# A change to a kernel

A Trainium2 kernel in raw Bass. Each change is traced through the code before it is run; then its result is given, and at the end why.

## The inputs

From the reference program:

~~~python
kernel_name = 'mk_xattn_ffn_d2_seqx_r8_77e9d5'
~~~

The reference program's inputs, by name, type and shape:

~~~text
x: float32 [4, 256, 256]
itok_BxS_13_99985: int32 [4, 256]
ctx_2048: float32 [4, 256, 256]
L0_ffn_weight: bfloat16 [256, 256]
L1_xattn_Wq: float32 [256, 256]
L1_xattn_bq: float32 [256]
L1_xattn_Wkv: float32 [256, 512]
L1_xattn_bkv: float32 [512]
L1_xattn_Wp: float32 [256, 256]
L1_xattn_bp: float32 [256]
L1_ffn_weight: float32 [256, 256]
L1_ffn_bias: float32 [256]
~~~

## The kernel

This version passes the check below. Parts that the changes do not touch are left out, as marked.

~~~python
from contextlib import ExitStack
import concourse.bass as bass
from concourse import mybir
P = 128
F32 = mybir.dt.float32
BF16 = mybir.dt.bfloat16
I16 = mybir.dt.int16
I32 = mybir.dt.int32
F16 = mybir.dt.float16
ALU = mybir.AluOpType
ACT = mybir.ActivationFunctionType
AX = mybir.AxisListType
EPS = 1e-5
ROUND = 1.5 * 2.0 ** 23
E4M3_MAX = 448.0
E4M3_MIN_NORMAL = 2.0 ** -6
E4M3_ROUND = 1.5 * 2.0 ** 20
LN255 = 5.541263545158426
VOCAB = 12500
FIRST_MAINS = 5
EARLY_NORMS = 3
ROOT_GROUPS = ((0, 1), (1, 3), (3, 5), (5, 7), (7, 8))
QT_BY_DVE = (5, 7)
KEY_PARTS = (7, 10)
KV_FIRST = 5
PARTS = 3
PAIRS = 4
WEIGH_LAG = 6
HALF_UNIT = 2.0 ** 24
DIVIDE_AT = 8
def build(nc, x, tok, ctx_in, w8, wq, bq, wkv, bkv, wp, bp, wt, bt, scratch, out):
    T = x.shape[0] * x.shape[1]
    D = x.shape[2]
    NT = T // P
    NK = ctx_in.shape[0] * ctx_in.shape[1]
    KT = NK // P
    E = ctx_in.shape[0]
    C = D // P
    H = 16
    HD = D // H
    NP = H // 2
    PER = VOCAB // E
    SCALE = 1.0 / HD ** 0.5
# ... lines 44 to 48 left out
    with ExitStack() as st:
        def sb(name, shape, dt=F32):
            return st.enter_context(nc.sbuf_tensor(name, shape, dt))
        def sem(name):
            return st.enter_context(nc.semaphore(name))
# ... lines 54 to 86 left out
        ctxT = sb("ctxT", [P, C, NK])
        wkv_s = sb("wkv_s", [P, C, 2 * D])
# ... lines 89 to 92 left out
        bkv_b = sb("bkv_b", [P, 2 * D])
# ... lines 94 to 102 left out
        kv = sb("kv", [P, KT, 2 * D])
        kmax = sb("kmax", [P, KT, H])
        kscale = sb("kscale", [P, KT, H])
        kinv = sb("kinv", [P, KT, H])
        kq = sb("kq", [P, KT, H, HD])
        krest = sb("krest", [P, KT, H, HD])
        ksplit = sb("ksplit", [P, KT * H, 4, HD], BF16)
# ... lines 110 to 147 left out
        G = 2
        NG = NT // G
# ... lines 150 to 167 left out
        linv = sb("linv", [P, H])
        att = krest[:, :, :, :].rearrange("p t h d -> p t (h d)")
        attT = sb("attT", [P, 2, 2 * C, P])
        x4 = vq
        ps = st.enter_context(nc.psum_tensor("ps", [P, 8, 512], F32))
        TRB = [4, 5]
        KVB = [6, 7]
        NS = 3
        PV_BANKS = [6, 7, 6]
        ld_ctx = [sem("ld_ctx0"), sem("ld_ctx1")]
        ld_tok, ld_wkv, ld_bkv = sem("ld_tok"), sem("ld_wkv"), sem("ld_bkv")
        ld_w8, ld_wt, ld_wq, ld_wp, ld_b = sem("ld_w8"), sem("ld_wt"), sem("ld_wq"), sem("ld_wp"), sem("ld_b")
        gathered = [sem(f"gathered{t}") for t in range(NT)]
        stored = sem("stored")
        consts, idents = sem("consts"), sem("idents")
# ... lines 183 to 186 left out
        sched_ready, extra_ready = sem("sched_ready"), sem("extra_ready")
        ctxT_full, ctxT_ready = sem("ctxT_full"), sem("ctxT_ready")
        kv_full, kv_ready = sem("kv_full"), sem("kv_ready")
        wide_full, wide_used = sem("wide_full"), sem("wide_used")
        w_ready = sem("w_ready")
        sums1_ready, rstd_ready, h_ready, h_late = sem("sums1_ready"), sem("rstd_ready"), sem("h_ready"), sem("h_late")
        sums2_ready, rstd2, h2_ready = sem("sums2_ready"), sem("rstd2"), sem("h2_ready")
        sums3_ready, rstd3, h3_ready = sem("sums3_ready"), sem("rstd3"), sem("h3_ready")
        sums4_ready, rstd4, h4_ready = sem("sums4_ready"), sem("rstd4"), sem("h4_ready")
        hT_full, hT_ready, z_full = sem("hT_full"), sem("hT_ready"), sem("z_full")
        gates_ready, gu_ready, guT_full, guT_ready = sem("gates_ready"), sem("gu_ready"), sem("guT_full"), sem("guT_ready")
        y_full, y_added = sem("y_full"), sem("y_added")
        kround, kd_ready, krest1 = sem("kround"), sem("kd_ready"), sem("krest1")
        khi, kmid, klo = sem("khi"), sem("kmid"), sem("klo")
        keys_turned = [sem(f"keys_turned{r}") for r in range(KT)]
        vmax_ready, vdiag_ready, vn_ready, vals_ready = sem("vmax_ready"), sem("vdiag_ready"), sem("vn_ready"), sem("vals_ready")
        scaled_wp = sem("scaled_wp")
        hmax_ready, hinv_ready, hdiv_ready = sem("hmax_ready"), sem("hinv_ready"), sem("hdiv_ready")
        h8_ready, h8T_full, h8T_ready = sem("h8_ready"), sem("h8T_full"), sem("h8T_ready")
# ... lines 206 to 215 left out
        def pair_turned(eng, t, w):
            eng.wait_ge(turned[w % PAIRS], t * (16 * (NP // PAIRS)) + 16 * (w // PAIRS + 1))
        def prob_of(w):
            return (prob_low if w % PAIRS < 2 else prob_high)[:, w % 2, :]
        def before(t, u, d=1):
            return (t, u - d) if u >= d else (t - 1, u - d + H)
        def count(t, u):
            return t * H + (u + 1)
        def first_tile(t):
            return t == 0
        def score_buffer(k, u):
            return (k * H + u) % NS
        def score_banks(k, u):
            first = 2 * score_buffer(k, u)
            return ps[:, first:first + 2, :].rearrange("p a n -> p (a n)")
        def tiles(engine, body):
            for t in range(NT):
                body(t, t % NS)
        job_list = [("main", t) for t in range(FIRST_MAINS)] + [("extra", e) for e in range(1, E)]
        job_list += [("main", t) for t in range(FIRST_MAINS, NT)]
        JOBS = len(job_list)
        def sums_step(t):
            return FIRST_MAINS + E + t // 2
        def wait_h(eng, t):
            if t < EARLY_NORMS:
                eng.wait_ge(h_ready, t + 1)
            else:
                eng.wait_ge(h_late, t - EARLY_NORMS + 1)
        def tiles_at(step):
            return [t for t in range(NT) if sums_step(t) == step]
        TURN_BANKS = [4, 5, 2, 3]
        PRODUCT_BANKS = [0, 1, 6, 7]
        block = st.enter_context(nc.Block())
        @block.sync
        def _(sp):
# ... lines 251 to 257 left out
            for b_s, b in ((bq_b, bq), (bp_b, bp), (bt_b, bt)):
                sp.dma_start(b_s[:, :], b.partition_broadcast(P)).then_inc(ld_b, 16)
            sp.wait_ge(consts, 6)
            sp.wait_ge(klo, 1)
            for r in range(KT):
                sp.dma_start_transpose(keysT[:, :, r * P:(r + 1) * P],
                                       ksplit[:, r * H:(r + 1) * H, :, :].rearrange("p a s d -> p (a s d)")).then_inc(
                                           keys_turned[r], 16)
            def attention(t, k):
                for w in range(NP):
                    sp.wait_ge(exp_done, count(t, 2 * w + 1))
                    if not (first_tile(t) and w < PAIRS):
                        sp.wait_ge(pv_done, count(*before(t, 2 * w + 1, 2 * PAIRS)))
                    sp.dma_start_transpose(probT[:, w % PAIRS, :, :], prob_of(w)).then_inc(turned[w % PAIRS], 16)
# ... lines 272 to 274 left out
        def _(pool):
            n = [0]
            def step(ins):
                n[0] += 1
                ins.then_inc(pool_done, 1)
                pool.wait_ge(pool_done, n[0])
            g = nc.gpsimd
            g.memset(identf[:, :], 0.0).then_inc(consts, 1)
            g.memset(identb[:, :], 0.0).then_inc(consts, 1)
            g.memset(onesf[:, :], 1.0).then_inc(consts, 1)
            g.memset(half[:, :], -0.5).then_inc(consts, 1)
            g.memset(ln255[:, :], LN255).then_inc(consts, 1)
            pool.wait_ge(consts, 5)
            for m in (identf, identb):
                g.affine_select(out=m[:, :], in_=m[:, :], compare_op=ALU.not_equal, fill=1.0, base=0,
# ... lines 290 to 294 left out
            g.iota(id_parts_i[:, :, 1, :], [[1, NT], [0, NT]], base=0, channel_multiplier=0).then_inc(rowid_ready, 1)
            g.iota(rowid_i[:, 0, :], [[P, NT]], base=0, channel_multiplier=1).then_inc(rowid_ready, 1)
            g.iota(rowid_i[:, 1, :], [[P, NT]], base=0, channel_multiplier=0).then_inc(rowid_ready, 1)
            pool.wait_ge(rowid_ready, 5)
            g.tensor_copy(id_parts[:, :, :, :], id_parts_i[:, :, :, :]).then_inc(rowid_ready, 1)
            g.tensor_copy(rowid[:, :, :], rowid_i[:, :, :]).then_inc(rowid_ready, 1)
            def gather(t):
                g.indirect_dma_start(xs[:, t, :], None, x_rows,
                                     bass.IndirectOffsetOnAxis(ap=token_of[:, t:t + 1], axis=0)).then_inc(gathered[t], 16)
            def inverse_root(lo, hi, signal=None):
                step(g.tensor_scalar(vareps[:, lo:hi], mv[:, lo:hi, 1], EPS, None, ALU.add))
                root = g.tensor_tensor(rstd[:, lo:hi], vareps[:, lo:hi], half[:, 0:hi - lo], ALU.pow)
                if signal is None:
                    step(root)
                else:
                    root.then_inc(signal, 1)
            def first_root(lo, hi):
                pool.wait_ge(sums1_ready, hi)
                if lo < EARLY_NORMS:
                    inverse_root(lo, hi, rstd_ready)
                    return
                inverse_root(lo, hi)
                for t in range(lo, hi):
                    root = g.tensor_scalar(nmr[:, t:t + 1], mv[:, t, 0:1], rstd[:, t:t + 1], -1.0, ALU.mult, ALU.mult)
                root.then_inc(rstd_ready, 1)
            pool.wait_ge(token_ready, 1)
            for t in range(3):
                gather(t)
            for k, (lo, hi) in enumerate(ROOT_GROUPS):
                first_root(lo, hi)
                for t in range(2 * k + 3, min(2 * k + 5, NT)):
                    gather(t)
            for t in range(NT):
                wait_h(pool, t)
            pool.wait_ge(sched_ready, 1)
            for e in range(E - 1):
                b = pool.value_load(start_tile[0:1, e:e + 1], min_val=0, max_val=NT - 1)
                g.tensor_copy(extra_h[:, e, :], hs[:, b, :]).then_inc(extra_ready, 1)
                g.tensor_copy(extra_mask[:, e:e + 1], extra[:, e, b].unsqueeze(1)).then_inc(extra_ready, 1)
            g.memset(ksplit[:, :, PARTS, :], 0.0).then_inc(consts, 1)
            k3 = krest[:, :, :, :].rearrange("p r h d -> p (r h) d")
            pool.wait_ge(kround, 2)
            g.tensor_tensor(krest[:, :, :, :], kq[:, :, :, :],
                            kscale[:, :, :].unsqueeze(3).broadcast_to([P, KT, H, HD]), ALU.mult).then_inc(kd_ready, 1)
            pool.wait_ge(khi, 2)
            g.tensor_tensor(k3, k3, ksplit[:, :, 0, :], ALU.subtract).then_inc(krest1, 1)
            for t in range(0, NT, 2):
                pool.wait_ge(sums2_ready, t + 2)
                inverse_root(t, t + 2)
                for i in range(t, t + 2):
                    g.tensor_scalar(nmr[:, i:i + 1], mv[:, i, 0:1], rstd[:, i:i + 1], -1.0,
                                    ALU.mult, ALU.mult).then_inc(rstd2, 1)
            pool.wait_ge(kmid, 2)
            g.tensor_tensor(ksplit[:, :, 2, :], k3, ksplit[:, :, 1, :], ALU.subtract).then_inc(klo, 1)
            pool.wait_ge(wide_used, 5)
            g.tensor_tensor(vq[:, :, :], kv[:, :, D:2 * D],
                            vinv[:, :].unsqueeze(1).broadcast_to([P, KT, D]), ALU.mult).then_inc(vn_ready, 1)
            for k in range(2):
                pool.wait_ge(sums3_ready, k + 1)
                inverse_root(k * NT // 2, (k + 1) * NT // 2, rstd3)
            def exp_bias(t, u):
                pool.wait_ge(max_ready, count(t, u))
                if not (first_tile(t) and u < 4):
                    pool.wait_ge(exp_done, count(*before(t, u, 4)))
                slot = slice(u % 4, u % 4 + 1)
                g.tensor_scalar(ebias[:, slot], nmax[:, slot], qcur[:, u:u + 1], LN255,
                                ALU.mult, ALU.add).then_inc(bias_ready, 1)
            def attention(t, k):
                if not first_tile(t):
                    pool.wait_ge(bias_ready, t * H)
                g.tensor_copy(qcur[:, :], qscale[:, t, :]).then_inc(qcur_ready, 1)
                pool.wait_ge(qcur_ready, t + 1)
                for u in range(H):
                    exp_bias(t, u)
                    if u == H // 2:
                        g.tensor_tensor(xs[:, t, :], xs[:, t, :], bp_b[:, :], ALU.add).then_inc(x3b_ready, 1)
            pool.wait_ge(ld_b, 48)
            pool.wait_ge(qinv_ready, 2)
            tiles(pool, attention)
            def fourth_root(g2):
                pool.wait_ge(sums4_ready, g2 + 1)
                inverse_root(G * g2, G * g2 + G, rstd4)
            def scatter_output(g2):
                pool.wait_ge(x4_ready, g2 + 1)
                for t in range(G * g2, G * g2 + G):
                    g.indirect_dma_start(out_rows, bass.IndirectOffsetOnAxis(ap=token_of[:, t:t + 1], axis=0),
                                         x4[:, t, :], None).then_inc(stored, 16)
# ... lines 382 to 400 left out
            def copy_hT(j):
                act.wait_ge(hT_full, j + 1)
                if j >= 2:
                    act.wait_ge(z_full, j - 1)
                a.copy(hT[:, j % 2, 0:C, :], ps[:, TRB[0], 0:D].rearrange("p (c q) -> p c q", c=C)).then_inc(hT_ready, 1)
            def gates(j):
                act.wait_ge(z_full, j + 1)
                if j >= 2:
                    act.wait_ge(gu_ready, j - 1)
                a.activation(sig[:, j % 2, :], ps[:, j % 2, 0:D], ACT.Sigmoid).then_inc(gates_ready, 1)
                a.activation(square[:, j % 2, :], ps[:, j % 2, 0:D], ACT.Square).then_inc(gates_ready, 1)
            def copy_guT(j):
                act.wait_ge(guT_full, j + 1)
                if j >= 2:
                    act.wait_ge(y_full, j - 1)
                a.copy(guT[:, j % 2, :, :], ps[:, TRB[1], 0:D].rearrange("p (c q) -> p c q", c=C)).then_inc(guT_ready, 1)
            def first_norm(t):
                act.wait_ge(rstd_ready, [k for k, (lo, hi) in enumerate(ROOT_GROUPS) if lo <= t < hi][0] + 1)
                a.activation(hs[:, t, :], xs[:, t, :], ACT.Identity, bias=nmr[:, t:t + 1],
                             scale=rstd[:, t:t + 1]).then_inc(h_late, 1)
            def second_norm(t):
                act.wait_ge(rstd2, t + 1)
                a.activation(hs[:, t, :], xs[:, t, :], ACT.Identity, bias=nmr[:, t:t + 1],
                             scale=rstd[:, t:t + 1]).then_inc(h2_ready, 1)
            def key_parts(s):
                k3 = krest[:, :, :, :].rearrange("p r h d -> p (r h) d")
                for i, (need, done) in enumerate(((kd_ready, khi), (krest1, kmid))):
                    if s - KEY_PARTS[i] in (0, 1):
                        rows = slice((s - KEY_PARTS[i]) * KT * H // 2, (s - KEY_PARTS[i] + 1) * KT * H // 2)
                        act.wait_ge(need, 1)
                        a.copy(ksplit[:, rows, i, :], k3[:, rows, :]).then_inc(done, 1)
# ... lines 432 to 451 left out
            def copy_h8(g):
                act.wait_ge(h8T_full, g + 1)
                if g >= 2:
                    act.wait_ge(o8_full, g - 1)
                a.copy(h8T[:, g % 2, :, :].rearrange("p c q -> p (c q)"),
                       ps[:, 6 + g % 2, :].bitcast(BF16)[:, 0:G * D]).then_inc(h8T_ready, 1)
            def scale_o8(g):
                act.wait_ge(o8_full, g + 1)
                if g >= 2:
                    act.wait_ge(x2_ready, g - 1)
                a.activation(o8[:, g % 2, :], ps[:, g % 2, :], ACT.Copy, scale=sab[:, 0:1]).then_inc(o8_ready, 1)
# ... lines 463 to 467 left out
            def copy_group(g, full, dst, bank, free_after, signal):
                act.wait_ge(full, g + 1)
                if g >= 2:
                    act.wait_ge(free_after, g - 1)
                a.copy(dst[:, g % 2, :, :].rearrange("p c q -> p (c q)"), ps[:, bank, :]).then_inc(signal, 1)
# ... lines 473 to 484 left out
            def head_exp(t, k, u):
                w = u // 2
                act.wait_ge(bias_ready, count(t, u))
                if u % 2 == 0 and not (first_tile(t) and w < PAIRS):
                    pair_turned(act, *((t, w - PAIRS) if w >= PAIRS else (t - 1, w - PAIRS + NP)))
                a.activation(prob_of(w)[:, (u % 2) * NK:(u % 2 + 1) * NK], score_banks(k, u), ACT.Exp,
                             bias=ebias[:, u % 4:u % 4 + 1], scale=qscale[:, t, u:u + 1],
                             accum_out=lsum[:, t, u:u + 1]).then_inc(exp_done, 1)
            def attention(t, k):
                for u in range(H):
                    head_exp(t, k, u)
            tiles(act, attention)
            def copy_att(g):
                copy_group(g, attT_full, attT, TURN_BANKS[g], proj_full, attT_ready)
            def copy_h4(g):
                copy_group(g, h4T_full, hT, TURN_BANKS[g], tern_full, h4T_ready)
# ... lines 501 to 509 left out
        def _(dve):
            v = nc.vector
            n = [0]
            def step(ins):
                n[0] += 1
                ins.then_inc(dve_done, 1)
                dve.wait_ge(dve_done, n[0])
# ... lines 517 to 557 left out
            v.tensor_scalar(start_tile[:, :], start_tile[:, :], P.bit_length() - 1, None,
                            ALU.arith_shift_right).then_inc(sched_ready, 1)
            wide_uses = [0]
            def wide_wait():
                wide_uses[0] += 1
                dve.wait_ge(wide_full, wide_uses[0])
            def wide_free(ins):
                ins.then_inc(wide_used, 1)
                dve.wait_ge(wide_used, wide_uses[0])
            def fp8_round(t, e, q, signal):
                step(v.tensor_scalar(e.bitcast(I32), t.bitcast(I32), 0x7F800000, None, ALU.bitwise_and))
                step(v.tensor_scalar(e, e, E4M3_MIN_NORMAL, E4M3_ROUND, ALU.max, ALU.mult))
                step(v.tensor_tensor(t, t, e, ALU.add))
                v.tensor_tensor(q, t, e, ALU.subtract).then_inc(signal, 1)
            def weights(r):
                if r == 0:
                    dve.wait_ge(ld_w8, 16)
                    v.tensor_reduce(wamax[:, :], w8_s[:, :, :], AX.XY, ALU.max,
                                    apply_absolute_value=True).then_inc(w_ready, 1)
                if r == 1:
                    wide_wait()
                    wide_free(v.tensor_reduce(w1[:, 0:1], ps[0:1, 5, 0:P], AX.X, ALU.max))
                    v.tensor_scalar(w1[:, 1:2], w1[:, 0:1], 1.0 / E4M3_MAX, 1e-12, ALU.mult, ALU.max).then_inc(w_ready, 1)
                if r == 3:
                    wide_wait()
                    wide_free(v.tensor_copy(w8scale[:, :], ps[:, 5, 0:1]))
                    step(v.reciprocal(w8inv[:, :], w8scale[:, :]))
                    step(v.tensor_scalar(w8t[:, :], w8_s[:, :, :].rearrange("p c n -> p (c n)"), w8inv[:, 0:1], None, ALU.mult))
                    fp8_round(w8t[:, :], w8e[:, :], w8q[:, :, :].rearrange("p c n -> p (c n)"), w_ready)
                if r == KT - 1:
                    wide_wait()
                    wide_free(v.tensor_copy(w8T[:, :, :].rearrange("p c n -> p (c n)"),
                                            ps[:, 7, :].bitcast(BF16)[:, 0:C * D]))
            def add_kv(r):
                dve.wait_ge(kv_full, r + 1)
                v.tensor_tensor(kv[:, r, :], ps[:, KVB[r % 2], :], bkv_b[:, :], ALU.add).then_inc(kv_ready, 1)
            def first_sums(t):
                dve.wait_ge(gathered[t], 16)
                step(v.bn_stats(stats[:, t, :], xs[:, t, :]))
                v.bn_aggr(mv[:, t, :], stats[:, t, :]).then_inc(sums1_ready, 1)
            def first_norm(t):
                dve.wait_ge(rstd_ready, 1 if t == 0 else 2)
                v.tensor_scalar(hs[:, t, :], xs[:, t, :], mv[:, t, 0:1], rstd[:, t:t + 1],
                                ALU.subtract, ALU.mult).then_inc(h_ready, 1)
            weights(0)
            dve.wait_ge(ld_bkv, 16)
            add_kv(0)
            add_kv(1)
            first_sums(0)
            weights(1)
            add_kv(2)
            first_sums(1)
            first_norm(0)
            add_kv(3)
            first_sums(2)
            weights(3)
            first_norm(1)
            first_norm(2)
            add_kv(4)
            kk = kv[:, :, 0:D].rearrange("p r (h d) -> p r h d", d=HD)
            def background(s):
                for t in ((3,), (4, 5), (6,), (7,))[s] if s < 4 else ():
                    first_sums(t)
                if s < KT - KV_FIRST:
                    add_kv(s + KV_FIRST)
                if s == 5:
                    weights(KT - 1)
                if s == 3:
                    dve.wait_ge(kv_ready, KT)
                    step(v.tensor_reduce(kmax[:, :, :], kk, AX.X, ALU.max, apply_absolute_value=True))
                    step(v.tensor_scalar(kscale[:, :, :], kmax[:, :, :], 1.0 / 127.0, 1e-8, ALU.mult, ALU.max))
                    step(v.reciprocal(kinv[:, :, :], kscale[:, :, :]))
                if s in (4, 5):
                    part = slice((s - 4) * KT // 2, (s - 3) * KT // 2)
                    step(v.tensor_tensor(kq[:, part, :, :], kk[:, part, :, :],
                                         kinv[:, part, :].unsqueeze(3).broadcast_to([P, KT // 2, H, HD]), ALU.mult))
                    k2 = kq[:, part, :, :].rearrange("p r h d -> p (r h d)")
                    v.tensor_scalar(k2, k2, ROUND, ROUND, ALU.add, ALU.subtract).then_inc(kround, 1)
                if s in (7, 8):
                    c = s - 7
                    v.tensor_reduce(vmax[:, c * P:(c + 1) * P], kv[:, :, D + c * P:D + (c + 1) * P].rearrange("p r c -> p c r"),
                                    AX.X, ALU.max, apply_absolute_value=True).then_inc(vmax_ready, 1)
                if s == 6:
                    dve.wait_ge(ld_wt, 16)
                    step(v.tensor_reduce(thr[:, :], wt_s[:, :, :], AX.X, ALU.add, apply_absolute_value=True))
                    v.tensor_scalar(nthr[:, :], thr[:, :], 1.0 / D, -0.7, ALU.mult, ALU.mult)
                    step(v.tensor_scalar(thr[:, :], thr[:, :], 1.0 / D, 0.7, ALU.mult, ALU.mult))
                    for c in range(C):
                        last = v.tensor_scalar(wlow[:, c, :], wt_s[:, c, :], nthr[:, c:c + 1], None, ALU.is_lt)
                    step(last)
                    for c in range(C):
                        last = v.scalar_tensor_tensor(wtern[:, c, :], wt_s[:, c, :], thr[:, c:c + 1], wlow[:, c, :],
                                                      ALU.is_gt, ALU.subtract)
                    last.then_inc(w_ready, 1)
                if s == 10:
                    wide_wait()
                    wide_free(v.tensor_reduce(vmaxT[:, :], ps[:, 7, 0:D].rearrange("p (c q) -> p c q", c=C),
                                              AX.X, ALU.max))
                    step(v.tensor_scalar(vscT[:, :], vmaxT[:, :], 1.0 / 127.0, 1e-8, ALU.mult, ALU.max))
                    step(v.reciprocal(vinvT[:, :], vscT[:, :]))
                    for c in range(C):
                        last = v.tensor_scalar(vdiag[:, c, :], identf[:, :], vinvT[:, c:c + 1], None, ALU.mult)
                    last.then_inc(vdiag_ready, 1)
                if s == JOBS + 1:
                    wide_wait()
                    wide_free(v.tensor_copy(vinv[:, :], ps[:, 7, 0:D]))
                if s == 11:
                    dve.wait_ge(ld_wp, 16)
                    for c in range(C):
                        last = v.tensor_scalar(wp_s[:, c, :], wp_s[:, c, :], vscT[:, c:c + 1], HALF_UNIT, ALU.mult, ALU.mult)
                    last.then_inc(scaled_wp, 1)
                if s == JOBS + 2:
                    wide_wait()
                    wide_free(v.tensor_copy(wtT[:, :, :].rearrange("p c n -> p (c n)"), ps[:, 7, :]))
            def largest_h(t):
                dve.wait_ge(h2_ready, t + 1)
                v.tensor_reduce(hmax[:, t:t + 1], hs[:, t, :], AX.X, ALU.max,
                                apply_absolute_value=True).then_inc(hmax_ready, 1)
            def gate(j):
                dve.wait_ge(gates_ready, 2 * j + 2)
                if j >= 2:
                    dve.wait_ge(guT_full, j - 1)
                v.tensor_tensor(gu[:, j % 2, :], square[:, j % 2, :], sig[:, j % 2, :], ALU.mult).then_inc(gu_ready, 1)
            def add_expert(j):
                y = ps[:, 2 + j % 2, 0:D]
                dve.wait_ge(y_full, j + 1)
                kind, which = job_list[j]
                if kind == "extra":
                    dve.wait_ge(extra_ready, 2 * which)
                    row, rows_mask = xs[:, first_tiles[which - 1], :], extra_mask[:, which - 1:which]
                else:
                    row, rows_mask = xs[:, which, :], is_main[:, which:which + 1]
                v.scalar_tensor_tensor(row, y, rows_mask, row, ALU.mult, ALU.add).then_inc(y_added, 1)
                dve.wait_ge(y_added, j + 1)
            def second_sums(t):
                step(v.bn_stats(stats[:, t, :], xs[:, t, :]))
                v.bn_aggr(mv[:, t, :], stats[:, t, :]).then_inc(sums2_ready, 1)
            dve.wait_ge(sched_ready, 1)
            first_tiles = [dve.value_load(start_tile[0:1, e:e + 1], min_val=0, max_val=NT - 1) for e in range(E - 1)]
            for s in range(JOBS + 2):
                if s < JOBS:
                    gate(s)
                if s >= 2:
                    add_expert(s - 2)
                for t in tiles_at(s):
# ... lines 703 to 712 left out
            wide_free(v.tensor_reduce(h1[:, 0:1], ps[0:1, 7, 0:P], AX.X, ALU.max))
            v.tensor_scalar(h1[:, 1:2], h1[:, 0:1], 1.0 / E4M3_MAX, 1e-12, ALU.mult, ALU.max).then_inc(hmax_ready, 1)
            wide_wait()
            wide_free(v.tensor_copy(hscale[:, :], ps[:, 7, 0:1]))
            v.tensor_tensor(sab[:, :], hscale[:, :], w8scale[:, :], ALU.mult)
            v.reciprocal(hinv[:, :], hscale[:, :]).then_inc(hinv_ready, 1)
            def tokens_of(a, g):
                return a[:, G * g:G * g + G, :].rearrange("p t d -> p (t d)")
# ... lines 721 to 743 left out
            def norm_tiles(lo, hi, signal):
                for t in range(lo, hi):
                    v.tensor_scalar(hs[:, t, :], xs[:, t, :], mv[:, t, 0:1], rstd[:, t:t + 1],
                                    ALU.subtract, ALU.mult).then_inc(signal, 1)
            def group_sums(g):
                for t in range(G * g, G * g + G):
                    v.bn_stats(stats[:, t, :], xs[:, t, :]).then_inc(dve_done, 1)
                n[0] += G
                dve.wait_ge(dve_done, n[0])
                for t in range(G * g, G * g + G):
                    last = v.bn_aggr(mv[:, t, :], stats[:, t, :])
                return last
# ... lines 756 to 770 left out
            def head_max(t, k, u):
                dve.wait_ge(s_full, count(t, u))
                if not (first_tile(t) and u < 4):
                    dve.wait_ge(bias_ready, count(*before(t, u, 4)))
                v.tensor_reduce(nmax[:, u % 4:u % 4 + 1], score_banks(k, u), AX.X, ALU.max,
                                negate=True).then_inc(max_ready, 1)
# ... lines 777 to 806 left out
            def invert_sums(t):
                dve.wait_ge(exp_done, count(t, H - 1))
                v.reciprocal(linv[:, :], lsum[:, t, :]).then_inc(linv_ready, 1)
            def divide(t, k):
                dve.wait_ge(linv_ready, t + 1)
                dve.wait_ge(pv_done, count(t, H - 1))
                v.tensor_tensor(att[:, t, :].rearrange("p (h d) -> p h d", d=HD),
                                ps[:, PV_BANKS[k % NS], 0:D].rearrange("p (h d) -> p h d", d=HD),
                                linv[:, :].unsqueeze(2).broadcast_to([P, H, HD]), ALU.mult).then_inc(att_ready, 1)
            def attention(t, k):
                for u in range(H):
                    if not (first_tile(t) and u < 2):
                        head_max(t, k, u)
                    if u == 1 and not first_tile(t):
                        invert_sums(t - 1)
                    if u == DIVIDE_AT and not first_tile(t):
                        divide(t - 1, k - 1)
            tiles(dve, attention)
            invert_sums(NT - 1)
            def fourth_norm(g):
                dve.wait_ge(rstd4, g + 1)
                norm_tiles(G * g, G * g + G, h4_ready)
                step(v.tensor_tensor(x4[:, G * g:G * g + G, :], xs[:, G * g:G * g + G, :],
                                     bt_b[:, :].unsqueeze(1).broadcast_to([P, G, D]), ALU.add))
            def add_projection(g):
                dve.wait_ge(proj_full, g + 1)
                step(v.tensor_tensor(tokens_of(xs, g), ps[:, PRODUCT_BANKS[g], :], tokens_of(xs, g), ALU.add))
                group_sums(g).then_inc(sums4_ready, 1)
            def add_ternary(g):
                dve.wait_ge(tern_full, g + 1)
                v.tensor_tensor(tokens_of(x4, g), ps[:, PRODUCT_BANKS[g], :], tokens_of(x4, g), ALU.add).then_inc(x4_ready, 1)
# ... lines 838 to 852 left out
        def _(pe):
# ... lines 854 to 864 left out
            def turn_ctx(g):
                pe.wait_ge(ld_ctx[g], 16)
                for c in range(C):
                    for r in range(4):
                        last = m.transpose(ps[:, 2 * g + c, r * P:(r + 1) * P], ctx[:, 4 * g + r, c * P:(c + 1) * P],
                                           identf[:, :])
                    last.then_inc(ctxT_full, 1)
# ... lines 872 to 877 left out
            turn_ctx(1)
            def weights(r):
                wide = ps[:, 5, :]
                if r == 1:
                    pe.wait_ge(w_ready, 1)
                    pe.wait_ge(sched_ready, 1)
                    m.transpose(wide[0:1, 0:P], wamax[:, 0:1], identf[:, :]).then_inc(wide_full, 1)
                if r == 2:
                    pe.wait_ge(w_ready, 2)
                    pe.wait_ge(wide_used, 1)
                    m.matmul(wide[:, 0:1], onesf[0:1, :], w1[:, 1:2], start=True, stop=True).then_inc(wide_full, 1)
                if r == KT - 1:
                    pe.wait_ge(w_ready, 3)
                    pe.wait_ge(kv_ready, KT)
                    pe.wait_ge(wide_used, 2)
                    for c in range(C):
                        for i in range(C):
                            last = m.transpose(ps[:, 7, :].bitcast(BF16)[:, i * D + c * P:i * D + (c + 1) * P],
                                               w8q[:, c, i * P:(i + 1) * P], identb[:, :])
                    last.then_inc(wide_full, 1)
            pe.wait_ge(ld_wkv, 16)
            def keys_values(r):
                pe.wait_ge(ctxT_ready, 4 if r >= 4 else 2)
                if r >= 2:
                    pe.wait_ge(kv_ready, r - 1)
                for c in range(C):
                    last = m.matmul(ps[:, KVB[r % 2], :], ctxT[:, c, r * P:(r + 1) * P], wkv_s[:, c, :],
                                    start=(c == 0), stop=(c == C - 1))
                last.then_inc(kv_full, 1)
            def expert_hT(j):
                kind, which = job_list[j]
                if kind == "extra":
                    pe.wait_ge(extra_ready, 2 * which - 1)
                    h = extra_h[:, which - 1, :]
                else:
                    wait_h(pe, which)
                    h = hs[:, which, :]
                if j >= 1:
                    pe.wait_ge(hT_ready, j)
                for c in range(C):
                    last = m.transpose(ps[:, TRB[0], c * P:(c + 1) * P], h[:, c * P:(c + 1) * P], identf[:, :])
                last.then_inc(hT_full, 1)
            def expert_of(j):
                kind, which = job_list[j]
                return which if kind == "extra" else tile_experts[which]
            def expert_z(j):
                pe.wait_ge(hT_ready, j + 1)
                if j >= 2:
                    pe.wait_ge(gates_ready, 2 * (j - 1))
                for c in range(C):
                    last = m.matmul(ps[:, j % 2, 0:D], hT[:, j % 2, c, :], ctxT_e[:, c, expert_of(j), :],
                                    start=(c == 0), stop=(c == C - 1))
                last.then_inc(z_full, 1)
            def expert_gu(j):
                pe.wait_ge(gu_ready, j + 1)
                if j >= 1:
                    pe.wait_ge(guT_ready, j)
                else:
                    pe.wait_ge(wide_used, 2)
                for c in range(C):
                    last = m.transpose(ps[:, TRB[1], c * P:(c + 1) * P], gu[:, j % 2, c * P:(c + 1) * P], identf[:, :])
                last.then_inc(guT_full, 1)
            def expert_y(j):
                pe.wait_ge(guT_ready, j + 1)
                if j >= 2:
                    pe.wait_ge(y_added, j - 1)
                for c in range(C):
                    last = m.matmul(ps[:, 2 + j % 2, 0:D], guT[:, j % 2, c, :], ctxT_e[:, c, expert_of(j), :],
                                    start=(c == 0), stop=(c == C - 1))
                last.then_inc(y_full, 1)
            def background(s):
                if s < KT - KV_FIRST:
                    keys_values(s + KV_FIRST)
                if s == 4:
                    weights(KT - 1)
                if s == 9:
                    pe.wait_ge(vmax_ready, 2)
                    for c in range(C):
                        last = m.transpose(ps[:, 7, c * P:(c + 1) * P], vmax[:, c * P:(c + 1) * P], identf[:, :])
                    last.then_inc(wide_full, 1)
                if s == 11:
                    pe.wait_ge(vdiag_ready, 1)
                    pe.wait_ge(wide_used, 4)
                    for c in range(C):
                        last = m.matmul(ps[:, 7, c * P:(c + 1) * P], onesf[:, :], vdiag[:, c, :], start=True, stop=True)
                    last.then_inc(wide_full, 1)
                if s == JOBS + 2:
                    pe.wait_ge(w_ready, 4)
                    pe.wait_ge(wide_used, 5)
                    for c in range(C):
                        for i in range(C):
                            last = m.transpose(ps[:, 7, i * D + c * P:i * D + (c + 1) * P],
                                               wtern[:, c, i * P:(i + 1) * P], identf[:, :])
                    last.then_inc(wide_full, 1)
            for r in range(KV_FIRST - 1):
                keys_values(r)
                if r in (1, 2):
                    weights(r)
            ctxT_e = ctxT[:, :, :].rearrange("p c (e d) -> p c e d", e=E)
            pe.wait_ge(sched_ready, 1)
            tile_experts = [pe.value_load(tile_expert[0:1, t:t + 1], min_val=0, max_val=E - 1) for t in range(NT)]
            expert_hT(0)
            keys_values(KV_FIRST - 1)
            for s in range(JOBS + 2):
                if 1 <= s and s + 1 < JOBS:
                    expert_hT(s + 1)
                if s < JOBS:
                    expert_z(s)
                if s == 0:
# ... lines 987 to 993 left out
            pe.wait_ge(hmax_ready, NT + 1)
            pe.wait_ge(wide_used, 6)
            m.transpose(ps[0:1, 7, 0:P], hmax1[:, 0:1], identf[:, :]).then_inc(wide_full, 1)
            pe.wait_ge(hmax_ready, NT + 2)
            pe.wait_ge(wide_used, 7)
            m.matmul(ps[:, 7, 0:1], onesf[0:1, :], h1[:, 1:2], start=True, stop=True).then_inc(wide_full, 1)
            pe.wait_ge(wide_used, 8)
            def h8_turn(g):
                pe.wait_ge(h8_ready, g + 1)
                if g >= 2:
                    pe.wait_ge(h8T_ready, g - 1)
                h8t = ps[:, 6 + g % 2, :].bitcast(BF16)
                for c in range(G * C):
                    last = m.transpose(h8t[:, c * P:(c + 1) * P], h8[:, g % 2, c * P:(c + 1) * P], identb[:, :])
                last.then_inc(h8T_full, 1)
            def h8_product(g):
                pe.wait_ge(h8T_ready, g + 1)
                if g >= 2:
                    pe.wait_ge(o8_ready, g - 1)
                for i in range(G):
                    for c in range(C):
                        last = m.matmul(ps[:, g % 2, i * D:(i + 1) * D], h8T[:, g % 2, i * C + c, :], w8T[:, c, :],
                                        start=(c == 0), stop=(c == C - 1))
                last.then_inc(o8_full, 1)
# ... lines 1018 to 1024 left out
            def turn_group(g, src, bank, need, full):
                pe.wait_ge(need, G * g + G)
                for t in range(G * g, G * g + G):
                    for c in range(C):
                        k = (t % G) * C + c
                        last = m.transpose(ps[:, bank, k * P:(k + 1) * P], src[:, t, c * P:(c + 1) * P], identf[:, :])
                last.then_inc(full, 1)
            def product_group(g, lhs, w, bank, need, full):
                pe.wait_ge(need, g + 1)
                for i in range(G):
                    for c in range(C):
                        last = m.matmul(ps[:, bank, i * D:(i + 1) * D], lhs[:, g % 2, i * C + c, :], w[:, c, :],
                                        start=(c == 0), stop=(c == C - 1))
                last.then_inc(full, 1)
# ... lines 1039 to 1043 left out
            def scores(t, k, u):
                if not (first_tile(t) and u < NS):
                    pe.wait_ge(exp_done, count(*before(t, u, NS)))
                bank = 2 * score_buffer(k, u)
                rows = slice(u % 2 * P // 2, (u % 2 + 1) * P // 2)
                for b in range(2):
                    last = m.matmul(ps[:, bank + b, :], qT[rows, t, u // 2, :], keysT[rows, u // 2, 512 * b:512 * b + 512],
                                    start=True, stop=True)
                last.then_inc(s_full, 1)
# ... lines 1053 to 1065 left out
            def weigh(t, k, u):
                pair_turned(pe, t, u // 2)
                if u == 0 and k % NS == 0 and not first_tile(t):
                    pe.wait_ge(att_ready, t)
                if u == 0 and k % NS == 2:
                    pe.wait_ge(att_ready, t - 1)
                out = ps[:, PV_BANKS[k % NS], u * HD:(u + 1) * HD]
                for r in range(KT):
                    last = m.matmul(out, probT[:, (u // 2) % PAIRS, (u % 2) * KT + r, :].bitcast(F16), vals[:, r, u * HD:(u + 1) * HD],
                                    start=(r == 0), stop=(r == KT - 1))
                last.then_inc(pv_done, 1)
            def attention(t, k):
                final = t == NT - 1
                for u in range(H):
                    if u + NS < H:
                        scores(t, k, u + NS)
                    elif not final:
                        scores(t + 1, k + 1, u + NS - H)
                    if u >= WEIGH_LAG:
                        weigh(t, k, u - WEIGH_LAG)
                    elif not first_tile(t):
                        weigh(t - 1, k - 1, u - WEIGH_LAG + H)
            def att_turn(g):
                turn_group(g, att, TURN_BANKS[g], att_ready, attT_full)
            def project(g):
                product_group(g, attT, wp_s, PRODUCT_BANKS[g], attT_ready, proj_full)
            def h4_turn(g):
                pe.wait_ge(attT_ready, g + 1)
                turn_group(g, hs, TURN_BANKS[g], h4_ready, h4T_full)
            def ternary(g):
                pe.wait_ge(sums4_ready, g + 1)
                product_group(g, hT, wtT, PRODUCT_BANKS[g], h4T_ready, tern_full)
# ... lines 1098 to 1102 left out
            def late_weigh(u):
                weigh(NT - 1, NT - 1, u)
# ... lines 1105 to 1126 left out
_NAMES = ["x", "itok_BxS_13_99985", "ctx_2048", "L0_ffn_weight", "L1_xattn_Wq", "L1_xattn_bq", "L1_xattn_Wkv",
          "L1_xattn_bkv", "L1_xattn_Wp", "L1_xattn_bp", "L1_ffn_weight", "L1_ffn_bias"]
def kernel(**inputs):
# ... lines 1130 to 1134 left out
    for name in _NAMES:
        a = np.ascontiguousarray(inputs[name])
        arrays[f"in_{name}"] = a
        args.append(nc.dram_tensor(f"in_{name}", a.shape, mybir.dt.from_np(a.dtype), kind="ExternalInput").ap())
    shape = inputs["x"].shape
    out = nc.dram_tensor("out_0", shape, mybir.dt.float32, kind="ExternalOutput").ap()
    scratch = nc.dram_tensor("scratch", (shape[0] * shape[1], shape[2] + 1), mybir.dt.float32, kind="Internal").ap()
# ... lines 1142 to 1145 left out
~~~

## The check

Each version is built for the chip and then run in the instruction-level simulator with its race detector on. The run must end, and the outputs must be finite and agree with the reference within bounds. A version can fail by a data race, a semaphore race, a deadlock, NaN or inf, wrong values, a read of memory that it has not written, or a refusal by the build. The simulator fills memory that was never written with NaN and refuses most reads of bytes that still belong to an earlier tile. The race detector takes semaphore waits and drains, with what follows from them, as order. Queue order serves between TensorE's matmuls and transposes, except in the row-tile case below; on another engine it does not order a compute instruction's write after an earlier compute instruction's read, whatever the distance. It also counts as data races, when nothing orders them, two engines on one PSUM bank and 32-partition quadrant, reads included; two matmuls from different row tiles of one tiling mode into one bank and quadrant; and two Pool instructions in which different Q7 cores both read or both write the same 16 partitions, the cores being counted from each operand's start partition. A wait on an engine's compute instruction covers its earlier compute instructions. Most reads of SBUF or PSUM bytes last written under another tensor's name are refused, padding included.

## Change 1, to the kernel above

~~~diff
--- before.py
+++ after.py
@@ -21,8 +21,8 @@
 EARLY_NORMS = 3
 ROOT_GROUPS = ((0, 1), (1, 3), (3, 5), (5, 7), (7, 8))
 QT_BY_DVE = (5, 7)
-KEY_PARTS = (7, 10)
-KV_FIRST = 5
+KEY_PARTS = (8, 10)
+GATHERS_FIRST = 5
 PARTS = 3
 PAIRS = 4
 WEIGH_LAG = 6
@@ -171,7 +171,7 @@
         x4 = vq
         ps = st.enter_context(nc.psum_tensor("ps", [P, 8, 512], F32))
         TRB = [4, 5]
-        KVB = [6, 7]
+        KVB = [6, 7, 2, 3]
         NS = 3
         PV_BANKS = [6, 7, 6]
         ld_ctx = [sem("ld_ctx0"), sem("ld_ctx1")]
@@ -196,7 +196,7 @@
         hT_full, hT_ready, z_full = sem("hT_full"), sem("hT_ready"), sem("z_full")
         gates_ready, gu_ready, guT_full, guT_ready = sem("gates_ready"), sem("gu_ready"), sem("guT_full"), sem("guT_ready")
         y_full, y_added = sem("y_full"), sem("y_added")
-        kround, kd_ready, krest1 = sem("kround"), sem("kd_ready"), sem("krest1")
+        kinv_ready, kdiv, kround, kd_ready, krest1 = sem("kinv_ready"), sem("kdiv"), sem("kround"), sem("kd_ready"), sem("krest1")
         khi, kmid, klo = sem("khi"), sem("kmid"), sem("klo")
         keys_turned = [sem(f"keys_turned{r}") for r in range(KT)]
         vmax_ready, vdiag_ready, vn_ready, vals_ready = sem("vmax_ready"), sem("vdiag_ready"), sem("vn_ready"), sem("vals_ready")
@@ -298,6 +298,7 @@
             pool.wait_ge(rowid_ready, 5)
             g.tensor_copy(id_parts[:, :, :, :], id_parts_i[:, :, :, :]).then_inc(rowid_ready, 1)
             g.tensor_copy(rowid[:, :, :], rowid_i[:, :, :]).then_inc(rowid_ready, 1)
+            g.memset(ksplit[:, :, PARTS, :], 0.0).then_inc(consts, 1)
             def gather(t):
                 g.indirect_dma_start(xs[:, t, :], None, x_rows,
                                      bass.IndirectOffsetOnAxis(ap=token_of[:, t:t + 1], axis=0)).then_inc(gathered[t], 16)
@@ -318,12 +319,15 @@
                     root = g.tensor_scalar(nmr[:, t:t + 1], mv[:, t, 0:1], rstd[:, t:t + 1], -1.0, ALU.mult, ALU.mult)
                 root.then_inc(rstd_ready, 1)
             pool.wait_ge(token_ready, 1)
-            for t in range(3):
+            for t in range(GATHERS_FIRST):
                 gather(t)
-            for k, (lo, hi) in enumerate(ROOT_GROUPS):
+            first_root(*ROOT_GROUPS[0])
+            gather(GATHERS_FIRST)
+            gather(GATHERS_FIRST + 1)
+            first_root(*ROOT_GROUPS[1])
+            gather(GATHERS_FIRST + 2)
+            for lo, hi in ROOT_GROUPS[2:]:
                 first_root(lo, hi)
-                for t in range(2 * k + 3, min(2 * k + 5, NT)):
-                    gather(t)
             for t in range(NT):
                 wait_h(pool, t)
             pool.wait_ge(sched_ready, 1)
@@ -331,8 +335,13 @@
                 b = pool.value_load(start_tile[0:1, e:e + 1], min_val=0, max_val=NT - 1)
                 g.tensor_copy(extra_h[:, e, :], hs[:, b, :]).then_inc(extra_ready, 1)
                 g.tensor_copy(extra_mask[:, e:e + 1], extra[:, e, b].unsqueeze(1)).then_inc(extra_ready, 1)
-            g.memset(ksplit[:, :, PARTS, :], 0.0).then_inc(consts, 1)
             k3 = krest[:, :, :, :].rearrange("p r h d -> p (r h) d")
+            kk = kv[:, :, 0:D].rearrange("p r (h d) -> p r h d", d=HD)
+            pool.wait_ge(kinv_ready, 1)
+            for i in range(2):
+                part = slice(i * KT // 2, (i + 1) * KT // 2)
+                g.tensor_tensor(kq[:, part, :, :], kk[:, part, :, :],
+                                kinv[:, part, :].unsqueeze(3).broadcast_to([P, KT // 2, H, HD]), ALU.mult).then_inc(kdiv, 1)
             pool.wait_ge(kround, 2)
             g.tensor_tensor(krest[:, :, :, :], kq[:, :, :, :],
                             kscale[:, :, :].unsqueeze(3).broadcast_to([P, KT, H, HD]), ALU.mult).then_inc(kd_ready, 1)
@@ -590,7 +599,7 @@
                                             ps[:, 7, :].bitcast(BF16)[:, 0:C * D]))
             def add_kv(r):
                 dve.wait_ge(kv_full, r + 1)
-                v.tensor_tensor(kv[:, r, :], ps[:, KVB[r % 2], :], bkv_b[:, :], ALU.add).then_inc(kv_ready, 1)
+                v.tensor_tensor(kv[:, r, :], ps[:, KVB[r % 4], :], bkv_b[:, :], ALU.add).then_inc(kv_ready, 1)
             def first_sums(t):
                 dve.wait_ge(gathered[t], 16)
                 step(v.bn_stats(stats[:, t, :], xs[:, t, :]))
@@ -600,44 +609,48 @@
                 v.tensor_scalar(hs[:, t, :], xs[:, t, :], mv[:, t, 0:1], rstd[:, t:t + 1],
                                 ALU.subtract, ALU.mult).then_inc(h_ready, 1)
             weights(0)
+            dve.wait_ge(sched_ready, 1)
+            first_tiles = [dve.value_load(start_tile[0:1, e:e + 1], min_val=0, max_val=NT - 1) for e in range(E - 1)]
             dve.wait_ge(ld_bkv, 16)
-            add_kv(0)
-            add_kv(1)
+            for r in range(3):
+                add_kv(r)
             first_sums(0)
             weights(1)
-            add_kv(2)
+            add_kv(3)
             first_sums(1)
             first_norm(0)
-            add_kv(3)
+            add_kv(4)
+            add_kv(5)
             first_sums(2)
-            weights(3)
+            add_kv(6)
+            first_sums(3)
+            add_kv(7)
             first_norm(1)
             first_norm(2)
-            add_kv(4)
+            first_sums(4)
             kk = kv[:, :, 0:D].rearrange("p r (h d) -> p r h d", d=HD)
             def background(s):
-                for t in ((3,), (4, 5), (6,), (7,))[s] if s < 4 else ():
-                    first_sums(t)
-                if s < KT - KV_FIRST:
-                    add_kv(s + KV_FIRST)
+                if s < 3:
+                    first_sums(s + 5)
+                if s == 1:
+                    weights(3)
                 if s == 5:
                     weights(KT - 1)
-                if s == 3:
+                if s == 0:
                     dve.wait_ge(kv_ready, KT)
                     step(v.tensor_reduce(kmax[:, :, :], kk, AX.X, ALU.max, apply_absolute_value=True))
                     step(v.tensor_scalar(kscale[:, :, :], kmax[:, :, :], 1.0 / 127.0, 1e-8, ALU.mult, ALU.max))
-                    step(v.reciprocal(kinv[:, :, :], kscale[:, :, :]))
-                if s in (4, 5):
-                    part = slice((s - 4) * KT // 2, (s - 3) * KT // 2)
-                    step(v.tensor_tensor(kq[:, part, :, :], kk[:, part, :, :],
-                                         kinv[:, part, :].unsqueeze(3).broadcast_to([P, KT // 2, H, HD]), ALU.mult))
+                    v.reciprocal(kinv[:, :, :], kscale[:, :, :]).then_inc(kinv_ready, 1)
+                if s in (5, 6):
+                    part = slice((s - 5) * KT // 2, (s - 4) * KT // 2)
+                    dve.wait_ge(kdiv, s - 4)
                     k2 = kq[:, part, :, :].rearrange("p r h d -> p (r h d)")
                     v.tensor_scalar(k2, k2, ROUND, ROUND, ALU.add, ALU.subtract).then_inc(kround, 1)
-                if s in (7, 8):
-                    c = s - 7
+                if s in (2, 3):
+                    c = s - 2
                     v.tensor_reduce(vmax[:, c * P:(c + 1) * P], kv[:, :, D + c * P:D + (c + 1) * P].rearrange("p r c -> p c r"),
                                     AX.X, ALU.max, apply_absolute_value=True).then_inc(vmax_ready, 1)
-                if s == 6:
+                if s == 7:
                     dve.wait_ge(ld_wt, 16)
                     step(v.tensor_reduce(thr[:, :], wt_s[:, :, :], AX.X, ALU.add, apply_absolute_value=True))
                     v.tensor_scalar(nthr[:, :], thr[:, :], 1.0 / D, -0.7, ALU.mult, ALU.mult)
@@ -649,7 +662,7 @@
                         last = v.scalar_tensor_tensor(wtern[:, c, :], wt_s[:, c, :], thr[:, c:c + 1], wlow[:, c, :],
                                                       ALU.is_gt, ALU.subtract)
                     last.then_inc(w_ready, 1)
-                if s == 10:
+                if s == 6:
                     wide_wait()
                     wide_free(v.tensor_reduce(vmaxT[:, :], ps[:, 7, 0:D].rearrange("p (c q) -> p c q", c=C),
                                               AX.X, ALU.max))
@@ -658,10 +671,10 @@
                     for c in range(C):
                         last = v.tensor_scalar(vdiag[:, c, :], identf[:, :], vinvT[:, c:c + 1], None, ALU.mult)
                     last.then_inc(vdiag_ready, 1)
-                if s == JOBS + 1:
+                if s == 10:
                     wide_wait()
                     wide_free(v.tensor_copy(vinv[:, :], ps[:, 7, 0:D]))
-                if s == 11:
+                if s == 8:
                     dve.wait_ge(ld_wp, 16)
                     for c in range(C):
                         last = v.tensor_scalar(wp_s[:, c, :], wp_s[:, c, :], vscT[:, c:c + 1], HALF_UNIT, ALU.mult, ALU.mult)
@@ -692,8 +705,6 @@
             def second_sums(t):
                 step(v.bn_stats(stats[:, t, :], xs[:, t, :]))
                 v.bn_aggr(mv[:, t, :], stats[:, t, :]).then_inc(sums2_ready, 1)
-            dve.wait_ge(sched_ready, 1)
-            first_tiles = [dve.value_load(start_tile[0:1, e:e + 1], min_val=0, max_val=NT - 1) for e in range(E - 1)]
             for s in range(JOBS + 2):
                 if s < JOBS:
                     gate(s)
@@ -897,11 +908,11 @@
                     last.then_inc(wide_full, 1)
             pe.wait_ge(ld_wkv, 16)
             def keys_values(r):
-                pe.wait_ge(ctxT_ready, 4 if r >= 4 else 2)
-                if r >= 2:
-                    pe.wait_ge(kv_ready, r - 1)
+                pe.wait_ge(ctxT_ready, 4 if r >= 2 else 2)
+                if r >= 4:
+                    pe.wait_ge(kv_ready, r - 3)
                 for c in range(C):
-                    last = m.matmul(ps[:, KVB[r % 2], :], ctxT[:, c, r * P:(r + 1) * P], wkv_s[:, c, :],
+                    last = m.matmul(ps[:, KVB[r % 4], :], ctxT[:, c, r * P:(r + 1) * P], wkv_s[:, c, :],
                                     start=(c == 0), stop=(c == C - 1))
                 last.then_inc(kv_full, 1)
             def expert_hT(j):
@@ -941,21 +952,21 @@
                 pe.wait_ge(guT_ready, j + 1)
                 if j >= 2:
                     pe.wait_ge(y_added, j - 1)
+                else:
+                    pe.wait_ge(kv_ready, KT)
                 for c in range(C):
                     last = m.matmul(ps[:, 2 + j % 2, 0:D], guT[:, j % 2, c, :], ctxT_e[:, c, expert_of(j), :],
                                     start=(c == 0), stop=(c == C - 1))
                 last.then_inc(y_full, 1)
             def background(s):
-                if s < KT - KV_FIRST:
-                    keys_values(s + KV_FIRST)
-                if s == 4:
+                if s == 3:
                     weights(KT - 1)
-                if s == 9:
+                if s == 5:
                     pe.wait_ge(vmax_ready, 2)
                     for c in range(C):
                         last = m.transpose(ps[:, 7, c * P:(c + 1) * P], vmax[:, c * P:(c + 1) * P], identf[:, :])
                     last.then_inc(wide_full, 1)
-                if s == 11:
+                if s == 8:
                     pe.wait_ge(vdiag_ready, 1)
                     pe.wait_ge(wide_used, 4)
                     for c in range(C):
@@ -969,15 +980,20 @@
                             last = m.transpose(ps[:, 7, i * D + c * P:i * D + (c + 1) * P],
                                                wtern[:, c, i * P:(i + 1) * P], identf[:, :])
                     last.then_inc(wide_full, 1)
-            for r in range(KV_FIRST - 1):
-                keys_values(r)
-                if r in (1, 2):
-                    weights(r)
-            ctxT_e = ctxT[:, :, :].rearrange("p c (e d) -> p c e d", e=E)
+            keys_values(0)
+            keys_values(1)
             pe.wait_ge(sched_ready, 1)
             tile_experts = [pe.value_load(tile_expert[0:1, t:t + 1], min_val=0, max_val=E - 1) for t in range(NT)]
+            ctxT_e = ctxT[:, :, :].rearrange("p c (e d) -> p c e d", e=E)
+            keys_values(2)
+            keys_values(3)
+            weights(1)
+            keys_values(4)
+            weights(2)
+            keys_values(5)
+            keys_values(6)
             expert_hT(0)
-            keys_values(KV_FIRST - 1)
+            keys_values(7)
             for s in range(JOBS + 2):
                 if 1 <= s and s + 1 < JOBS:
                     expert_hT(s + 1)
~~~

### Trace

**Step 1. Hunks in order.**
- Constants: `KEY_PARTS` becomes (8, 10); `KV_FIRST` gives way to `GATHERS_FIRST = 5`.
- `KVB = [6, 7, 2, 3]`: key/value products rotate over four PSUM banks.
- New semaphores `kinv_ready`, `kdiv`.
- Pool: the `ksplit` memset moves early; gathers are reordered; Pool now writes `kq` from `kv` and `kinv`.
- DVE: `add_kv` indexes `r % 4`. The value loads and all eight `add_kv` now come before the loop; `weights(3)` moves to s=1, kmax to s=0, rounding to 5 and 6, vmax to 2 and 3, ternary to 7, vmaxT to 6, vinv to 10, wp to 8.
- PE: `keys_values` waits change, `expert_y` gains `kv_ready >= KT`, `weights(KT-1)` moves to s=3, the vmax transpose to s=5 and the vdiag product to s=8; the prologue is reordered.

**Step 2. Sizes.** `ksplit` and `keysT` use NK with KT = NK/128; `ctxT_e` splits NK into E·D. Two ctx halves of four tiles give KT = 8 and NK = 1024. C = 2 gives D = 256 and E = 4. NT = 8, so JOBS = 8 + 3 = 11, with jobs 5, 6 and 7 the extras.

**Step 3. Do banks 2 and 3 hold something else when keys_values writes them?** `turn_ctx(1)` writes banks 2 and 3. r = 2 and 3 wait `ctxT_ready >= 4`, after the four evacuations (the ACT lines are left out, but four counts match four `ctxT_full` increments). r = 4 waits `kv_ready >= 1` (bank 6), r = 7 waits 4 (bank 3). `expert_y(0)` and `expert_y(1)` write banks 2 and 3 after `kv_ready >= 8`. Bank reuse here is ordered.

**Step 4. Does the prologue complete?** PE: kv0, kv1, `sched_ready`, kv2, kv3, weights(1), kv4, weights(2), kv5, kv6, hT(0), kv7. DVE: add 0-2, sums(0), weights(1), which needs `wide_full` 1, issued by PE after kv3. PE needs only `w_ready` 1 for it. kv4 needs `kv_ready` 1. add 3, sums(1), then norm(0) needs Pool's first root, which waits `sums1_ready` 1. hT(0) needs that norm, which precedes add 4. add 7 follows kv7; norm(1) needs `sums1_ready` 3, met by sums(2). Five gathers are issued before any root, so sums(3) and sums(4) do not block. No cycle.

**Step 5. `wide_used` 2 now comes from DVE background(1); can PE's `expert_gu(0)` block it?** `expert_gu(0)` waits `wide_used >= 2`. DVE reaches background(1) after gate(1), which needs `gates_ready` 4, hence `expert_z(1)`. The lines placing `expert_gu` in PE's loop are left out. The bound JOBS + 2, with DVE adding job s-2, suits gu(s-1) at step s, after `expert_z(s)`. At s=1, z(1) is then issued before gu(0), and DVE gets through. Were it gu(s), this would hang, but that cannot be read here and the loop shape speaks against it.

**Step 6. Pool's kq.** Pool waits `kinv_ready` 1, whose increment is on the reciprocal, after steps on kmax and kscale and after `kv_ready >= 8`. `kv`, `kinv` and `kscale` are therefore complete. All operands are SBUF, legal for GpSimd. DVE waits `kdiv` 1 at s=5 and 2 at s=6 before rounding in place; Pool waits `kround` 2 before reading. Pool gets to kq after all `wait_h`; the last statistics, tile 7, are at DVE s=2. No cycle.

**Step 7. ksplit memset.** It is the sixth `consts` increment. Pool's own wait for 5 comes before it, and sync's wait for 6 still covers it. It writes part index 3 only, apart from the later parts 0, 1 and 2.

**Step 8. Wide uses by number.** DVE: weights(1) is 1, weights(3) at s=1 is 2, weights(7) at s=5 is 3, vmaxT at s=6 is 4, vinv at s=10 is 5, wtT at s=13 is 6. PE `wide_full`: weights(1), weights(2), weights(7) at s=3, vmax at s=5, vdiag at s=8, ternary at s=13. The orders agree, so counting is right. `w_ready`: 1, 2, 3 (s=1), 4 (s=7), also in order.

**Step 9. Is bank 7 free when PE writes use 4?** PE at s=3 puts the w8q transposes in bank 7 and raises `wide_full` to 3. DVE evacuates them only in background(5): `wide_free(v.tensor_copy(w8T..., ps[:, 7, :]...))`, raising `wide_used` to 3. PE at s=5 runs `pe.wait_ge(vmax_ready, 2)`, then `m.transpose(ps[:, 7, c * P:(c + 1) * P], vmax...)`. There is no wait on `wide_used >= 3`. `vmax_ready` reaches 2 at DVE s=3, two steps before the copy.

**Step 10. Does another wait order them?** By PE's s=5:
- `expert_y(3)` waits `y_added >= 2`: `add_expert(1)`, DVE s=3.
- `expert_gu(4)` waits `gu_ready >= 5`: gate(4), at the start of DVE s=4.
- `expert_z(5)` waits `gates_ready >= 8` and `hT_ready >= 6`: ACT, whose `gates(5)` itself would wait only `gu_ready >= 4`.
- `expert_hT(6)` waits `extra_ready >= 3`: Pool, depending on DVE s=2.

The strongest gives DVE as far as gate(4), before background(4) and background(5). Even gu(5) placed at s=5 would reach only gate(5), which DVE issues before background(5). Nothing covers the copy.

**Step 11. Why did the old placement hold?** The transpose stood at s=9 with the copy at DVE s=5. Its `vmax_ready` 2 was raised at DVE s=8, after the copy, so that wait implied it. Moving vmax to 2 and 3 while the copy stays at 5 removes that implication.

**Step 12. What does it do?** DVE's wait for `wide_full >= 3` holds already, so it does not stop the copy from meeting use 4. The Trainium skill's page on PSUM says two engines on one bank and quadrant at once raise an error, and its rule is to guard by bank and quadrant. Here a TensorE write and a VectorE read hit the same bytes with no order; w8T could also take vmax values.

**Step 13. Remaining places.** vdiag at PE s=8 waits `vdiag_ready` and `wide_used >= 4`. The ternary transpose waits 5. `vscT` is made at s=6, before s=8. Key parts at ACT s=8 wait `kd_ready`, which follows `kround` 2 at DVE s=6. No further fault.

**Step 14. Weighing.** The bank 7 overwrite is unordered on every schedule and precedes any comparison of outputs. The possible hang in step 5 rests on unseen lines and is unlikely. The race detector should report PE's vmax transpose against DVE's w8T copy.

Verdict before the run: it fails with a data race (chance of passing: 5 in 100).

### Result

The version produced NaN or inf.

~~~text
NonfiniteError: ps has 115 nan elements, 0.17547607421875%
~~~

## Trying a fix

Step 9 found it. The message's percentage makes 115 of 65536, the size of the `w8T` copy's 128 by 512 BF16 view: F32 `vmax` low halves read as NaN. The transpose needs `wide_used` 3; copying at s=4 keeps that wait one step behind DVE.

~~~diff
--- before.py
+++ after.py
@@ -635,5 +635,5 @@
                 if s == 1:
                     weights(3)
-                if s == 5:
+                if s == 4:
                     weights(KT - 1)
                 if s == 0:
@@ -964,4 +964,5 @@
                 if s == 5:
                     pe.wait_ge(vmax_ready, 2)
+                    pe.wait_ge(wide_used, 3)
                     for c in range(C):
                         last = m.transpose(ps[:, 7, c * P:(c + 1) * P], vmax[:, c * P:(c + 1) * P], identf[:, :])
~~~

The wait puts bank 7's fourth use after the `w8T` copy. PE fills at s=3, DVE copies at s=4 and PE waits at s=5, the one-step spacing of the kernel before the change, so a cycle is unlikely although part of PE's loop is left out. DVE's wide uses keep their order: 2 at s=1, 3 at s=4, 4 at s=6. The remaining risk is a second fault that the NaN stopped the run from reaching. Chance of passing: 87 in 100.

The patched version passed the check.

The run confirms that the wait and the move together end the NaN; the patched version was not run on a chip. By the code, `pe.wait_ge(wide_used, 3)` is what orders PE's `vmax` transpose after the `w8T` copy, whether DVE issues the copy at s=4 or at s=5. The move to s=4 is not proven needed. The move alone would not order the two: step 10's strongest wait reaches gate(4), before `background(4)`. That rests on the place of `expert_gu` in PE's loop, whose lines are left out.

## Why change 1 failed

A bank may be refilled only after its reader has finished. After change 1 nothing ordered PE's `vmax` transpose into bank 7 after DVE's `w8T` copy out of it. Before the change `vmax_ready` reached 2 at DVE s=8, after the copy at s=5, and so protected it.

A chip could be harmed too, depending on timing (not run): nothing protects `w8T` there, and the PSUM page adds a collision error if the accesses coincide.

The trace in hindsight. Steps 9 to 11 found the real place and the missing wait, and their counts hold. The error lies in step 14 and in the verdict. Step 12's "w8T could also take vmax values" is true, but the trace did not go on to ask what those values are when read as BF16. Step 14 said "The race detector should report PE's vmax transpose against DVE's w8T copy", assuming without a check that the race report would come first.

The printed code shows two dtypes over the same bytes: `vmax` is transposed as fp32 through `identf`, while the copy reads `ps[:, 7, :].bitcast(BF16)`. Low fp32 halves are roughly random bits, and about one in 256 has an all-ones BF16 exponent, so some 128 of 32768 should be NaN or inf. The check also fails on non-finite data on the way. That made a NaN failure a strong rival to a reported data race.

The possible hang of step 5 does not exist in the patched version, which keeps the `wide_used` 2 placement and ends.

To carry over. When a use of a shared buffer, or a signal that a refill of it relies on, is moved, check that each refill still waits for the previous reader, directly or by implication. Where the new data has another dtype than that reader's view, work out what the reinterpreted bits give, since NaN may be reported instead of the race.
